# A change to a kernel

A Trainium2 kernel in raw Bass. Each change is traced through the code before it is run; then its result is given, and at the end why.

## The inputs

From the reference program:

~~~python
kernel_name = 'mk_xattn_ffn_d1_seqx_r8_1ece05'
~~~

The reference program's inputs, by name, type and shape:

~~~text
x: float32 [16, 256, 128]
ctx_768: float32 [16, 64, 96]
L0_xattn_Wq: float32 [128, 128]
L0_xattn_bq: float32 [128]
L0_xattn_Wk: float32 [96, 128]
L0_xattn_bk: float32 [128]
L0_xattn_Wv: float32 [96, 128]
L0_xattn_bv: float32 [128]
L0_xattn_Wo: float32 [128, 128]
L0_xattn_bo: float32 [128]
L0_ffn_gate_w: float32 [64, 128]
L0_ffn_gate_bias: float32 [64]
L0_ffn_eg_w: float32 [64, 64, 128]
L0_ffn_eu_w: float32 [64, 64, 128]
L0_ffn_ed_w: float32 [64, 128, 64]
L0_ffn_sg_w: float32 [128, 128]
L0_ffn_su_w: float32 [128, 128]
L0_ffn_sd_w: float32 [128, 128]
~~~

## The kernel

This version passes the check below. Parts that the changes do not touch are left out, as marked.

~~~python
from contextlib import ExitStack
import numpy as np
import concourse.bass as bass
from concourse import mybir
F32 = mybir.dt.float32
BF16 = mybir.dt.bfloat16
I32 = mybir.dt.int32
U32 = mybir.dt.uint32
ALU = mybir.AluOpType
ACT = mybir.ActivationFunctionType
AX = mybir.AxisListType
P = 128
B = 16
TPB = 2
TOK = TPB * P
KV = 64
D = 128
DC = 96
NH = 16
DH = D // NH
HP = NH // 2
VW = 32
RG = 4
HR = NH // RG
CHUNK = 2 * TOK
E = 64
INTER = 64
G = 8
TOPK = 6
QUAD = 4
SLOTS = 4
PAGES = E + B * TOK * TOPK // P
NQ = PAGES // QUAD
CODE, EXPERT, WEIGHT = D, D + 1, D + 2
PC = D + 3
FILL = B * TOK * TOPK // P // B
# ... lines 37 to 39 left out
NO_CODE = 1000000
SCALE = 1.0 / float(np.sqrt(DH))
# ... lines 42 to 51 stand in the diff
            return ctx.enter_context(nc.sbuf_tensor(name, shape, dt))
        def ps(name, cols):
            return ctx.enter_context(nc.psum_tensor(name, [P, cols], F32))
        def sem(name):
            return ctx.enter_context(nc.semaphore(name))
        bank_s = ps("bank_s", RG * CHUNK)
        bank_q = ps("bank_q", 512)
        bank_o = ps("bank_o", 512)
        bank_r = ps("bank_r", 512)
# ... lines 61 to 70 left out
        xb = sb("xb", [P, B * TPB, D])
        ident = sb("ident", [P, P])
        before = sb("before", [P, P])
        before_h = sb("before_h", [P, P], BF16)
        ones_h = sb("ones_h", [P, P], BF16)
        head_mask = sb("head_mask", [P, NH])
        mask_r = sb("mask_r", [P, HR])
        pick = sb("pick", [P, HR, KV])
        iota_e = sb("iota_e", [P, E])
        zeros = sb("zeros", [P, E])
# ... lines 81 to 84 left out
        bq_s = sb("bq_s", [D, 1])
        bqs_s = sb("bqs_s", [D, 1])
        bk_s = sb("bk_s", [D, 1])
        bv_s = sb("bv_s", [D, 1])
        bv_rep = sb("bv_rep", [D, P])
        bo_s = sb("bo_s", [P, D])
        bias_s = sb("bias_s", [P, D])
# ... lines 92 to 98 stand in the diff
        raw_w = sb("raw_w", [P, 6, P])
        st1 = sb("st1", [P, TPB, 6])
# ... lines 101 to 113 stand in the diff
        minus_max_t = sb("minus_max_t", [P, TOK])
        p_t = sb("p_t", [P, RG, CHUNK])
# ... lines 116 to 119 left out
        xn2 = [sb(f"xn2_{i}", [P, TPB, D]) for i in range(2)]
        x2_t = sb("x2_t", [P, TOK])
        sig = sb("sig", [P, TPB, E])
        score = sb("score", [P, TPB, E])
# ... lines 124 to 128 left out
        top = sb("top", [P, TPB, 8])
        top_at = sb("top_at", [P, TPB, 8], U32)
# ... lines 131 to 153 stand in the diff
        digits = sb("digits", [1, QUAD])
        expert_i = [sb(f"expert_i{j}", [1, 1], I32) for j in range(SLOTS)]
        y_s = [sb(f"y_s{j}", [P, QUAD, D]) for j in range(SLOTS)]
        pxt = [sb(f"pxt{j}", [P, QUAD * P]) for j in range(2)]
        s_act = sb("s_act", [P, QUAD, INTER])
        h_s = [sb(f"h_s{j}", [P, QUAD, INTER]) for j in range(2)]
# ... lines 160 to 166 left out
        x_first, x_rest, const_in, gate_in = sem("x_first"), sem("x_rest"), sem("const_in"), sem("gate_in")
        ctx_in, raw_in, prefilled = sem("ctx_in"), sem("raw_in"), sem("prefilled")
        values_zeroed = sem("values_zeroed")
        silu_loaded = sem("silu_loaded")
        zeroed, made, halved, empty_ready = sem("zeroed"), sem("made"), sem("halved"), sem("empty_ready")
# ... lines 172 to 187 stand in the diff
        scattered = [sem(f"scattered{t}") for t in range(TPB)]
        wgu_done, wgu_ready, wd_done, wd_ready = sem("wgu_done"), sem("wgu_ready"), sem("wd_done"), sem("wd_ready")
        page_in = [sem(f"page_in{j}") for j in range(SLOTS)]
        y_out = [sem(f"y_out{j}") for j in range(SLOTS)]
        pxt_done, pxt_ready, gu_done, act_ready, h_ready = sem("pxt_done"), sem("pxt_ready"), sem("gu_done"), sem("act_ready"), sem("h_ready")
        ht_done, ht_ready, y_done, y_ready = sem("ht_done"), sem("ht_ready"), sem("y_done"), sem("y_ready")
        sh_gate, sh_silu, sh_up, sh_ready, sh_done, sh_added = (sem("sh_gate"), sem("sh_silu"), sem("sh_up"), sem("sh_ready"),
                                                                sem("sh_done"), sem("sh_added"))
        ys_in = [sem(f"ys_in{j}") for j in range(SLOTS)]
        empty_zeroed, added, summed, out_done = sem("empty_zeroed"), sem("added"), sem("summed"), sem("out_done")
# ... lines 198 to 209 left out
        def stages(b):
            return 0 <= b + 2 < B, b + 1 < B, 0 <= b < B, 1 <= b <= B, 2 <= b <= B + 1, 3 <= b
        def phase1(body):
            for b in range(-1, 4):
                body(b, b % 2)
            return range(4, B - 4, 2), range(B - 4, B + 3)
        block = ctx.enter_context(nc.Block())
        @block.sync
        def _(sp):
# ... lines 219 to 248 left out
            sp.dma_start(raw_w[:, 4, :], sd).then_inc(raw_in, 16)
            sp.wait_ge(empty_ready, 1)
# ... lines 251 to 256 left out
            for b in range(4, B - 1):
                load_batch(b)
                prefill(b + 4)
            sp.wait_ge(wd_done, B)
            load_raw(B - 1)
            prefill(FILLS - 2)
            prefill(FILLS - 1)
            for t in range(TPB):
                sp.wait_ge(scattered[t], 16 * TOPK * B)
            def load_quads(i, first):
                for j in range(SLOTS):
                    q = i * SLOTS + j
                    if not first:
                        sp.wait_ge(code_ready, q - SLOTS + 1)
                    sp.dma_start(pg[j][:, :, :], quad_v[bass.ds(q, 1), :, :, :].rearrange(
# ... lines 272 to 275 left out
            for j in range(SLOTS):
                sp.wait_ge(y_out[j], 16 * QUAD * NQ // SLOTS)
            sp.wait_ge(gu_done, NQ)
            def load_results(i, first):
                for j in range(SLOTS):
                    n = i * SLOTS + j
                    if not first:
                        sp.wait_ge(summed, n - SLOTS + 1)
                    sp.dma_start(ys[j], ys_v[:, bass.ds(n * 2, 2), :, :]).then_inc(ys_in[j], 16)
            load_results(0, True)
            for i in range(1, B // SLOTS):
                load_results(i, False)
            sp.wait_ge(out_done, 16 * B)
        @block.gpsimd
        def _(pool):
            pool.memset(ident[:, :], 0.0).then_inc(zeroed, 1)
# ... lines 292 to 298 stand in the diff
            pool.wait_ge(zeroed, 3)
            pool.affine_select(out=ident[:, :], in_=ident[:, :], compare_op=ALU.not_equal, fill=1.0, base=0,
                               pattern=[[-1, P]], channel_multiplier=1).then_inc(made, 1)
            pool.affine_select(out=before[:, :], in_=before[:, :], compare_op=ALU.is_ge, fill=0.0, base=-1,
                               pattern=[[1, P]], channel_multiplier=-1).then_inc(made, 1)
            pool.affine_select(out=head_mask[:, :], in_=head_mask[:, :], compare_op=ALU.is_ge, fill=0.0, base=0,
                               pattern=[[-DH, NH]], channel_multiplier=1).then_inc(halved, 1)
            pool.wait_ge(halved, 1)
            pool.affine_select(out=head_mask[:, :], in_=head_mask[:, :], compare_op=ALU.is_ge, fill=0.0, base=DH - 1,
# ... lines 308 to 380 stand in the diff
                    pool.wait_ge(code_ready, q + 1)
                    pool.wait_ge(y_ready, q + 1)
                    for g in range(QUAD):
                        pool.indirect_dma_start(out=results[:, :], out_offset=bass.IndirectOffsetOnAxis(
                            ap=codes[j][:, g:g + 1], axis=0), in_=y_s[j][:, g, :], in_offset=None,
                            bounds_check=B * TOK * TOPK - 1, oob_is_err=False).then_inc(y_out[j], 16)
# ... lines 387 to 389 left out
        def _(act):
            def copy(dst, src):
                return act.activation(dst, src, ACT.Copy)
            def transposed_x(n):
                act.wait_ge(xt_done, n + 1)
                copy(xn_t[:, :], bank_q[:, 0:TOK]).then_inc(xts_ready, 1)
# ... lines 396 to 403 stand in the diff
                copy(x_all[:, bass.ds(n * TOK, TOK)], bank_r[:, 0:TOK]).then_inc(x2t_ready, 1)
            def transposed_max(b):
                act.wait_ge(mxt_done, b + 1)
                copy(minus_max_t[:, :], bank_s[:, RG * CHUNK - TOK:]).then_inc(mxt_ready, 1)
            def exps(b):
                if b > 0:
                    act.wait_ge(pv_done, b)
                for c in range(RG):
                    act.wait_ge(chunk_done, RG * b + c + 1)
                    act.activation(p_t[:, c, :], chunk[c], ACT.Exp).then_inc(p_ready, 1)
# ... lines 414 to 423 stand in the diff
                for h in range(2):
                    rows = slice(h * KV, (h + 1) * KV)
# ... lines 426 to 443 stand in the diff
                     bank_w[:, :].rearrange("p (u e i) -> p u e i", u=2, e=4)).then_inc(wgu_ready, 1)
            def down_weights(w):
                act.wait_ge(wd_done, w + 2)
                for a in range(2):
                    copy(w_d[:, bass.ds(4 * w, 4), :].rearrange("p (j a) h -> p j a h", a=2)[:, :, a, :],
                         bank_w[a * INTER:(a + 1) * INTER, 0:2 * P].rearrange("p (j h) -> p j h", j=2)).then_inc(wd_ready, 1)
            def body(b, side):
# ... lines 451 to 469 stand in the diff
                    copy(o_t[:, :], bank_o[:, 0:TOK]).then_inc(ot_ready, 1)
# ... lines 471 to 487 stand in the diff
            copy(sg_t[:, :], bank_w[:, 0:P]).then_inc(wgu_ready, 1)
            copy(su_t[:, :], bank_w[:, P:2 * P]).then_inc(wgu_ready, 1)
            act.wait_ge(wd_done, 1)
            copy(sd_t[:, :], bank_w[:, 0:P]).then_inc(wd_ready, 2)
            loop, last = phase1(body)
# ... lines 493 to 500 left out
            def page_result(i, j, first):
# ... lines 502 to 505 left out
                for g in range(QUAD):
                    scaled = act.activation(y_s[j][:, g, :], bank_o[:, g * D:(g + 1) * D], ACT.Identity,
                                            scale=scales[j][:, g:g + 1])
# ... lines 509 to 540 left out
        def _(dve):
# ... lines 542 to 559 left out
            def aggregate(st, mv, mv_done):
                for t in range(TPB):
                    dve.bn_aggr(mv[:, t, :], st[:, t, :]).then_inc(mv_done, 1)
# ... lines 563 to 566 left out
            def routing(n, fillers):
                at = {}
                def chained(name, ins):
                    at[name] = len(at) + 1
                    ins.then_inc(route, 1)
                def after(name):
                    dve.wait_ge(route, n * ROUTE_STEPS + at[name])
# ... lines 574 to 589 stand in the diff
                after("groups")
                filler()
                for t in range(TPB):
                    chained(("top_groups", t), dve.max(grp_top[:, t, :], grp[:, t, :]))
                filler()
# ... lines 595 to 616 left out
                after(("chosen", 1))
                dve.tensor_scalar(chosen[:, :, :], msk_rep[:, :, 0:E], TAKEN, None, ALU.is_lt).then_inc(chosen_ready, 1)
                after("divisor")
                chained("factor", dve.reciprocal(wsum[:, :], wsum[:, :]))
                after("factor")
# ... lines 622 to 677 stand in the diff
                dve.reciprocal(rsum[:, :].rearrange("p (a v) -> p a v", v=2), pv[:, :, :, DH]).then_inc(rsum_done, 1)
            def divide_by_sum(b):
                dve.wait_ge(rsum_done, b + 1)
                dve.tensor_tensor(o_s[:, :, :].rearrange("p (a v) d -> p a v d", v=2), pv[:, :, :, 0:DH],
                                  rsum[:, :].rearrange("p (a v) -> p a v", v=2).unsqueeze(3).to_broadcast([P, TPB * HP, 2, DH]),
                                  ALU.mult).then_inc(o_ready, 1)
            def add_attention(b):
                dve.wait_ge(wo_done, b + 1)
                xt = xb[:, bass.ds(TPB * b, TPB), :]
                dve.tensor_tensor(xt, bank_o[:, TOK:2 * TOK].rearrange("p (t h) -> p t h", h=D), xt, ALU.add).then_inc(x2_done, 1)
            def residual_stats(n):
                for t in range(TPB):
                    stats(n, t, st2, st2_done)
            def first_stats(n, t):
# ... lines 692 to 697 stand in the diff
                    dve.wait_ge(scores_done, b + 1)
                    for j in range(TPB):
                        maxima(b, j)
                if s3:
# ... lines 702 to 730 stand in the diff
                    step()
            dve.wait_ge(x_first, 16)
            for t in range(TPB):
# ... lines 734 to 742 stand in the diff
            dve.wait_ge(values_zeroed, 2)
            for i in range(2):
                dve.memset(v_s[i][0:KV, :, DH:DH + 1], 1.0)
                dve.memset(v_s[i][KV:P, :, 2 * DH + 1:2 * DH + 2], 1.0)
            dve.wait_ge(x_rest, 16)
            dve.wait_ge(mv1_done, TPB)
            for t in range(TPB):
                stats(1, t, st1, st1_done)
            loop, last = phase1(body)
# ... lines 752 to 811 left out
        def _(pe):
            def transposes(outs, ins, done):
                for o, i in zip(outs, ins):
                    k = i.shape[0]
                    last = pe.transpose(o, i, ident[0:k, 0:k])
                last.then_inc(done, 1)
            def mm(dst, w, v):
                return pe.matmul(dst, w, v, start=True, stop=True)
# ... lines 820 to 826 left out
            def project(n):
# ... lines 828 to 830 left out
                mm(bank_q[:, TOK + KV:TOK + KV + D], ctx_t[:, :], wv_s[:, :]).then_inc(qkv_done, 1)
            def transpose_x2(n, side):
                pe.wait_ge(xn2_ready, TPB * (n + 1))
                pe.wait_ge(ranks_ready, n)
                transposes([bank_r[:, t * P:(t + 1) * P] for t in range(TPB)], [xn2[side][:, t, :] for t in range(TPB)], x2t_done)
            def logits(n):
                pe.wait_ge(x2t_ready, 2 * (n + 1))
                for t in range(TPB):
                    last = mm(bank_r[:, TOK + t * E:TOK + (t + 1) * E], x2_t[:, t * P:(t + 1) * P], gw_t[:, :])
# ... lines 840 to 848 stand in the diff
                transposes([bank_w[:, i * P:(i + 1) * P] for i in range(len(slots))], [raw_w[:, s, :] for s in slots], wgu_done)
            def down_weights(w):
                pe.wait_ge(wgu_ready, w + 2)
# ... lines 852 to 858 stand in the diff
                    for r in range(RG):
                        rows = slice(r * VW, (r + 1) * VW)
                        last = mm(chunk[r][:, j * TOK:(j + 1) * TOK], q_t[b % 2][rows, j * P:(j + 1) * P], k_exp[b % 2][rows, :])
                last.then_inc(scores_done, 1)
# ... lines 863 to 885 left out
            def values(b):
                pe.wait_ge(p_ready, RG * (b + 1))
                for a in range(HP):
                    j, half = a % RG, a // RG
                    last = mm(bank_o[j * VW:(j + 1) * VW, half * TOK:(half + 1) * TOK], v_s[b % 2][:, a, :],
                              p_t[:, a // 2, (a % 2) * TOK:(a % 2 + 1) * TOK])
                last.then_inc(pv_done, 1)
            def transpose_back(b):
                pe.wait_ge(raw_ready, b + 1)
                transposes([bank_o[:, i * P:(i + 1) * P] for i in range(2 * TPB)],
                           [o_raw[:, i % 2, (i // 2) * P:(i // 2 + 1) * P] for i in range(2 * TPB)], back_done)
            def body(b, side):
                s0, s1, s2, so, s3, s4 = stages(b)
                if s1:
                    transpose_x(b + 1)
                if so:
                    pe.wait_ge(vblk_ready, 2 * b)
# ... lines 903 to 918 stand in the diff
                if so:
                    pe.wait_ge(o_ready, b)
                    o_flat = o_s[:, :, :].rearrange("p h d -> p (h d)")
                    transposes([bank_o[:, t * P:(t + 1) * P] for t in range(TPB)],
                               [o_flat[:, t * P:(t + 1) * P] for t in range(TPB)], ot_done)
                if s1:
                    scores(b + 1)
                if so:
                    pe.wait_ge(ot_ready, b)
                    for t in range(TPB):
                        y = bank_o[:, TOK + t * D:TOK + (t + 1) * D]
                        pe.matmul(y, ident[:, :], bias_s[:, :], start=True, stop=False)
                        last = pe.matmul(y, o_t[:, t * P:(t + 1) * P], wo_s[:, :], start=False, stop=True)
                    last.then_inc(wo_done, 1)
                if s2:
                    gate_up_weights(b + 1, (0, 1, 2, 3))
                    down_weights(b + 1)
# ... lines 936 to 945 left out
            loop, last = phase1(body)
# ... lines 947 to 959 left out
            def gate_up(q, j, e):
                pe.wait_ge(pxt_ready, q + 1)
                for g in range(QUAD):
                    last = mm(gu_ps[j % 2][:, g * P:(g + 1) * P], pxt[j % 2][:, g * P:(g + 1) * P],
# ... lines 964 to 971 left out
            def down(q, j, e, first):
# ... lines 973 to 975 left out
                for g in range(QUAD):
                    last = mm(bank_o[:, g * D:(g + 1) * D], h_t[j % 2][:, g, :],
# ... lines 978 to 1033 left out
    args.append(nc.dram_tensor("pages", (PAGES * P, PC), F32, kind="Internal").ap())
# ... lines 1035 to 1037 left out
~~~

## The check

Each version is built for the chip and then run in the instruction-level simulator with its race detector on. The run must end, and the outputs must be finite and agree with the reference within bounds. A version can fail by a data race, a semaphore race, a deadlock, NaN or inf, wrong values, a read of memory that it has not written, or a refusal by the build. The simulator fills memory that was never written with NaN and refuses most reads of bytes that still belong to an earlier tile.

## Change 1, to the kernel above

~~~diff
--- before.py
+++ after.py
@@ -42,10 +42,10 @@
 EPS = 1e-5
 BIG = 3.0e38
 TAKEN = -1.0e38
-ROUTE_STEPS = 20
-PLACE_STEPS = 21
+ROUTE_STEPS = 18
+PLACE_STEPS = 30
 NCONST = 9
-MADE = 12
+MADE = 13
 def build(nc, x, ctx_rows, wq, bq, wk, bk, wv, bv, wo, bo, gate_w, gate_bias, eg, eu, ed, sg, su, sd, out, pages, results):
     with ExitStack() as ctx:
         def sb(name, shape, dt=F32):
@@ -92,7 +92,8 @@
         gw_t = sb("gw_t", [D, E])
         gw_raw = sb("gw_raw", [E, D])
         gb_s = sb("gb_s", [P, E])
-        eps_s = sb("eps_s", [P, 2 * TPB])
+        gb_half = sb("gb_half", [P, E])
+        bkm_s = sb("bkm_s", [P, HR])
         minus_half = sb("minus_half", [P, 2 * TPB])
         empty = sb("empty", [P, FILL, PC])
         ctx_s = sb("ctx_s", [P, DC])
@@ -101,13 +102,13 @@
         mv = sb("mv", [P, 2 * TPB, 2])
         mv1, mv2 = mv[:, 0:TPB, :], mv[:, TPB:, :]
         ve = sb("ve", [P, 2 * TPB])
+        nmr = [sb(f"nmr{i}", [P, 2 * TPB]) for i in range(2)]
         rstd = [sb(f"rstd{i}", [P, 2 * TPB]) for i in range(2)]
         st2 = sb("st2", [P, TPB, 6])
         xn = sb("xn", [P, TPB, D])
         xn_t = sb("xn_t", [P, TOK])
         ctx_t = sb("ctx_t", [DC, P])
         q_t = [sb(f"q_t{i}", [P, TOK]) for i in range(2)]
-        k_t = sb("k_t", [P, KV])
         k_exp = [sb(f"k_exp{i}", [P, HR * KV]) for i in range(2)]
         v_s = [sb(f"v_s{i}", [P, HP, VW]) for i in range(2)]
         minus_max = sb("minus_max", [P, TPB, P])
@@ -131,23 +132,27 @@
         wsum = sb("wsum", [P, TPB])
         weight = sb("weight", [P, TPB, TOPK])
         chosen = sb("chosen", [P, TPB, E], BF16)
-        ranks = sb("ranks", [P, 2, TPB, E])
+        ranks = sb("ranks", [P, TPB + 1, E])
         fill = sb("fill", [P, E])
         base2 = sb("base2", [P, E])
         next_page = [sb(f"next_page{t}", [P, E]) for t in range(TPB)]
-        rank = sb("rank", [P, E])
+        rank = sb("rank", [P, TPB, E])
         filled_to = sb("filled_to", [P, E])
+        full = sb("full", [P, E])
         opens = sb("opens", [P, E])
+        first = sb("first", [P, E])
         jump = sb("jump", [P, E])
-        jumped = sb("jumped", [P, E])
-        row = sb("row", [P, E])
+        jumped = sb("jumped", [P, TPB, E])
+        row = sb("row", [P, TPB, E])
         move = sb("move", [P, E])
         picked = sb("picked", [P, TOPK, E])
-        expert_f = [sb(f"expert_f{t}", [P, TOPK]) for t in range(TPB)]
-        place = [sb(f"place{t}", [P, TOPK]) for t in range(TPB)]
-        place_i = [sb(f"place_i{t}", [P, TOPK], I32) for t in range(TPB)]
-        payload = [sb(f"payload{t}", [P, TOPK, PC]) for t in range(TPB)]
-        pg = [sb(f"pg{j}", [P, QUAD, PC]) for j in range(SLOTS)]
+        expert_f = sb("expert_f", [P, TPB, TOPK])
+        place = sb("place", [P, TPB, TOPK])
+        place_i = [[sb(f"place_i{i}_{t}", [P, TOPK], I32) for t in range(TPB)] for i in range(2)]
+        pg_all = sb("pg", [P, SLOTS * QUAD, PC])
+        pg = [pg_all[:, j * QUAD:(j + 1) * QUAD, :] for j in range(SLOTS)]
+        payload = [buf.rearrange("p (t k) c -> p t k c", t=TPB)
+                   for buf in (sb("payload", [P, TPB * TOPK, PC])[:, :, :], pg_all[:, 0:TPB * TOPK, :])]
         codes = [sb(f"codes{j}", [P, QUAD], I32) for j in range(SLOTS)]
         scales = [sb(f"scales{j}", [P, QUAD]) for j in range(SLOTS)]
         digit = sb("digit", [1, QUAD])
@@ -172,16 +177,16 @@
         dve_made, bvrep_ready, bias_done, bias_ready = sem("dve_made"), sem("bvrep_ready"), sem("bias_done"), sem("bias_ready")
         gwt_done, gwt_ready = sem("gwt_done"), sem("gwt_ready")
         st1_done, mv1_done, st2_done, mv2_done = sem("st1_done"), sem("mv1_done"), sem("st2_done"), sem("mv2_done")
-        ve_done, rstd_done = sem("ve_done"), sem("rstd_done")
-        xc_ready, xn_ready, xt_done, xts_ready = sem("xc_ready"), sem("xn_ready"), sem("xt_done"), sem("xts_ready")
-        qkv_done, k_ready, q_ready = sem("qkv_done"), sem("k_ready"), sem("q_ready")
+        ve_done, rstd_done, nmr_done = sem("ve_done"), sem("rstd_done"), sem("nmr_done")
+        xn_ready, xt_done, xts_ready = sem("xn_ready"), sem("xt_done"), sem("xts_ready")
+        qkv_done, q_ready = sem("qkv_done"), sem("q_ready")
         kexp_ready, vblk_ready = sem("kexp_ready"), sem("vblk_ready")
         scores_done, mx_done, mxt_done, mxt_ready = sem("scores_done"), sem("mx_done"), sem("mxt_done"), sem("mxt_ready")
         chunk_done, p_ready, pv_done = sem("chunk_done"), sem("p_ready"), sem("pv_done")
         raw_ready, back_done = sem("raw_ready"), sem("back_done")
         rsum_done, o_ready, ot_done, ot_ready = sem("rsum_done"), sem("o_ready"), sem("ot_done"), sem("ot_ready")
         wo_done, x2_done = sem("wo_done"), sem("x2_done")
-        x2c_ready, xn2_ready, x2t_done, x2t_ready = sem("x2c_ready"), sem("xn2_ready"), sem("x2t_done"), sem("x2t_ready")
+        xn2_ready, x2t_done, x2t_ready = sem("xn2_ready"), sem("x2t_done"), sem("x2t_ready")
         logit_done, sig_ready, route, chosen_ready = sem("logit_done"), sem("sig_ready"), sem("route"), sem("chosen_ready")
         ranks_done, ranks_ready, placed = sem("ranks_done"), sem("ranks_ready"), sem("placed")
         payload_x, place_ready, code_ready, digits_done, packed = sem("payload_x"), sem("place_ready"), sem("code_ready"), sem("digits_done"), sem("packed")
@@ -292,7 +297,6 @@
             pool.memset(before[:, :], 1.0).then_inc(zeroed, 1)
             pool.memset(head_mask[:, :], 1.0).then_inc(zeroed, 1)
             pool.memset(zeros[:, :], 0.0).then_inc(made, 1)
-            pool.memset(eps_s[:, :], EPS).then_inc(made, 1)
             pool.memset(minus_half[:, :], -0.5).then_inc(made, 1)
             pool.memset(grp[:, :, G:], BIG).then_inc(made, 1)
             pool.memset(msk[:, :, E:], BIG).then_inc(made, 1)
@@ -308,73 +312,45 @@
                                pattern=[[DH, NH]], channel_multiplier=-1).then_inc(made, 1)
             pool.iota(iota_e[:, :], [[1, E]], base=0, channel_multiplier=0,
                       allow_small_or_imprecise_dtypes=True).then_inc(made, 1)
-            pool.iota(base2[:, :], [[P, E]], base=2 * P, channel_multiplier=0,
+            pool.iota(base2[:, :], [[P, E]], base=P, channel_multiplier=0,
                       allow_small_or_imprecise_dtypes=True).then_inc(made, 1)
-            for t in range(TPB):
-                pool.iota(payload[t][:, :, CODE].bitcast(I32), [[1, TOPK]], base=t * P * TOPK - TOK * TOPK,
-                          channel_multiplier=TOPK).then_inc(made, 1)
+            for i in range(2):
+                for t in range(TPB):
+                    pool.iota(payload[i][:, t, :, CODE].bitcast(I32), [[1, TOPK]], base=(t * P + (i - 2) * TOK) * TOPK,
+                              channel_multiplier=TOPK).then_inc(made, 1)
             for i in range(2):
                 pool.memset(v_s[i][:, :, :], 0.0).then_inc(values_zeroed, 1)
-            def inverse_deviations(b, side, first, after):
-                part = slice(first, after)
-                pool.tensor_tensor(ve[:, part], mv[:, part, 1], eps_s[:, part], ALU.add).then_inc(ve_done, 1)
+            def inverse_deviations(b):
+                s0, s1, s2, so, s3, s4 = stages(b)
+                part = slice(0 if s0 else TPB, 2 * TPB if s3 else TPB)
                 pool.wait_ge(ve_done, b + 3)
-                pool.tensor_tensor(rstd[side][:, part], ve[:, part], minus_half[:, part], ALU.pow).then_inc(rstd_done, 1)
-            def centre(n, dst, part, centred):
-                pool.tensor_tensor(dst[:, :, :], xb[:, bass.ds(TPB * n, TPB), :], mv[:, part, 0:1].to_broadcast([P, TPB, D]),
-                                   ALU.subtract).then_inc(centred, 1)
-            of_x, of_x2 = slice(0, TPB), slice(TPB, 2 * TPB)
-            def expand_k(n):
-                pool.wait_ge(k_ready, n + 1)
-                pool.tensor_tensor(k_exp[n % 2][:, :].rearrange("p (h k) -> p h k", k=KV),
-                                   k_t[:, :].unsqueeze(1).to_broadcast([P, HR, KV]),
-                                   mask_r[:, :].unsqueeze(2).to_broadcast([P, HR, KV]),
-                                   ALU.mult).then_inc(kexp_ready, 1)
+                if s0 and b > -1:
+                    pool.wait_ge(xn_ready, TPB * (b + 1))
+                if b > 3:
+                    pool.wait_ge(xn2_ready, TPB * min(b - 3, B))
+                pool.tensor_tensor(rstd[b % 2][:, part], ve[:, part], minus_half[:, part], ALU.pow).then_inc(rstd_done, 1)
             def wait_payload(n, t):
                 pool.wait_ge(place_ready, TPB * n + t + 1)
                 pool.wait_ge(payload_x, TPB * n + t + 1)
                 pool.wait_ge(prefilled, 16 * (n + FILLS_AHEAD))
-            def scatter(t, ks=range(TOPK)):
-                for k in ks:
+            def scatter(n, t):
+                wait_payload(n, t)
+                for k in range(TOPK):
                     pool.indirect_dma_start(out=pages[:, :], out_offset=bass.IndirectOffsetOnAxis(
-                        ap=place_i[t][:, k:k + 1], axis=0), in_=payload[t][:, k, :],
+                        ap=place_i[n % 2][t][:, k:k + 1], axis=0), in_=payload[n % 2][:, t, k, :],
                         in_offset=None).then_inc(scattered[t], 16)
-            def body(b, side):
+            def body(b):
                 s0, s1, s2, so, s3, s4 = stages(b)
-                if s3:
-                    pool.wait_ge(mv2_done, TPB * (b - 1))
-                    if not isinstance(b, int) or b >= 4:
-                        pool.wait_ge(payload_x, TPB * (b - 3))
-                    centre(b - 2, xn2[side], of_x2, x2c_ready)
-                if s0:
-                    pool.wait_ge(mv1_done, TPB * (b + 3))
-                    pool.wait_ge(xt_done, b + 2)
+                if b >= 4:
+                    scatter(b - 4, 0)
+                if b == 4:
+                    scatter(b - 4, 1)
                 if s0 or s3:
-                    inverse_deviations(b, side, 0 if s0 else TPB, 2 * TPB if s3 else TPB)
-                if s3:
-                    pool.wait_ge(rstd_done, b + 3)
-                    pool.wait_ge(x2c_ready, b - 1)
-                    pool.tensor_tensor(xn2[side][:, :, :], xn2[side][:, :, :],
-                                       rstd[side][:, of_x2].unsqueeze(2).to_broadcast([P, TPB, D]), ALU.mult).then_inc(xn2_ready, TPB)
-                if s0:
-                    centre(b + 2, xn, of_x, xc_ready)
-                if s1:
-                    expand_k(b + 1)
-                if s4:
-                    wait_payload(b - 3, 0)
-                    scatter(0)
-                    wait_payload(b - 3, 1)
-                    scatter(1)
-            pool.wait_ge(dve_made, 1)
-            pool.wait_ge(mv1_done, TPB)
-            inverse_deviations(-2, 0, 0, TPB)
-            centre(0, xn, of_x, xc_ready)
-            loop, last = phase1(body)
-            for b in range(loop.start, loop.stop, loop.step):
-                body(b, 0)
-                body(b + 1, 1)
-            for b in last:
-                body(b, b % 2)
+                    inverse_deviations(b)
+                if b > 4:
+                    scatter(b - 4, 1)
+            for b in range(-2, B + 4):
+                body(b)
             def quads(i):
                 for j in range(SLOTS):
                     q = i * SLOTS + j
@@ -396,8 +372,10 @@
                 copy(ctx_t[:, :], bank_q[0:DC, TOK:TOK + P]).then_inc(xts_ready, 1)
             def evacuate_qk(n):
                 act.wait_ge(qkv_done, n + 1)
-                act.activation(k_t[:, :], bank_q[:, TOK:TOK + KV], ACT.Identity, bias=bk_s[:, 0:1]).then_inc(k_ready, 1)
                 act.activation(q_t[n % 2][:, :], bank_q[:, 0:TOK], ACT.Identity, bias=bqs_s[:, 0:1], scale=SCALE).then_inc(q_ready, 1)
+                for i in range(HR):
+                    act.activation(k_exp[n % 2][:, i * KV:(i + 1) * KV], bank_q[:, TOK:TOK + KV], ACT.Identity,
+                                   bias=bkm_s[:, i:i + 1], scale=mask_r[:, i:i + 1]).then_inc(kexp_ready, 1)
             def transposed_x2(n):
                 act.wait_ge(x2t_done, n + 1)
                 copy(x2_t[:, :], bank_r[:, 0:TOK]).then_inc(x2t_ready, 1)
@@ -414,10 +392,10 @@
             def copy_raw(b):
                 act.wait_ge(pv_done, b + 1)
                 copy(o_raw[:, :, :].rearrange("p s q -> p (s q)"), bank_o[:, :]).then_inc(raw_ready, 1)
-            def sigmoid_exp(n):
+            def half_tanh(n):
                 act.wait_ge(logit_done, n + 1)
-                act.activation(sig[:, :, :].rearrange("p t e -> p (t e)"), bank_r[:, TOK:TOK + TPB * E], ACT.Exp,
-                               scale=-1.0).then_inc(sig_ready, 1)
+                act.activation(sig[:, :, :].rearrange("p t e -> p (t e)"), bank_r[:, TOK:TOK + TPB * E], ACT.Tanh,
+                               scale=0.5).then_inc(sig_ready, 1)
             def evacuate_v(n):
                 if n > 1:
                     act.wait_ge(pv_done, n - 1)
@@ -426,18 +404,27 @@
                     copy(v_s[n % 2][rows, :, h * (DH + 1):h * (DH + 1) + DH],
                          bank_q[rows, TOK + KV:TOK + KV + D].rearrange("p (a h d) -> p a h d", h=2, d=DH)[
                              :, :, h, :]).then_inc(vblk_ready, 1)
-            def scale_x(n, side):
-                act.wait_ge(xc_ready, n + 1)
+            def normalise(n, tile, dst, side, at, done):
+                act.wait_ge(nmr_done, at + 3)
                 for t in range(TPB):
-                    act.activation(xn[:, t, :], xn[:, t, :], ACT.Identity, scale=rstd[side][:, t:t + 1]).then_inc(xn_ready, 1)
+                    c = tile + t
+                    act.activation(dst[:, t, :], xb[:, TPB * n + t, :], ACT.Identity, bias=nmr[side][:, c:c + 1],
+                                   scale=rstd[side][:, c:c + 1]).then_inc(done, 1)
+            def normalise_x(n, side):
+                normalise(n, 0, xn, side, n - 2, xn_ready)
+            def normalise_x2(n, side):
+                if n >= 2:
+                    act.wait_ge(payload_x, TPB * (n - 1))
+                normalise(n, TPB, xn2[side], side, n + 2, xn2_ready)
             def copy_ranks(n):
                 act.wait_ge(ranks_done, n + 1)
-                act.wait_ge(placed, PLACE_STEPS * TPB * n)
-                copy(ranks[:, :, :, :].rearrange("p a t e -> p (a t e)"), bank_r[:, 0:TOK]).then_inc(ranks_ready, 1)
+                act.wait_ge(placed, PLACE_STEPS * n)
+                copy(ranks[:, :, :].rearrange("p a e -> p (a e)"), bank_r[:, 0:(TPB + 1) * E]).then_inc(ranks_ready, 1)
             def fill_payload(n, side, t):
                 act.wait_ge(xn2_ready, TPB * n + t + 1)
-                act.wait_ge(scattered[t], 16 * TOPK * n)
-                copy(payload[t][:, :, 0:D], xn2[side][:, t, :].unsqueeze(1).to_broadcast([P, TOPK, D])).then_inc(payload_x, 1)
+                if n >= 2:
+                    act.wait_ge(scattered[t], 16 * TOPK * (n - 1))
+                copy(payload[n % 2][:, t, :, 0:D], xn2[side][:, t, :].unsqueeze(1).to_broadcast([P, TOPK, D])).then_inc(payload_x, 1)
             def gate_up_weights(w):
                 act.wait_ge(wgu_done, w + 2)
                 copy(w_gu[:, bass.ds(4 * w, 4), :].rearrange("p e (u i) -> p u e i", u=2),
@@ -451,19 +438,21 @@
                 s0, s1, s2, so, s3, s4 = stages(b)
                 if s1:
                     transposed_x(b + 1)
+                if s4:
+                    copy_ranks(b - 3)
                 if so:
                     copy_raw(b - 1)
                 if s2:
                     transposed_max(b)
-                if s4:
-                    copy_ranks(b - 3)
                 if s1:
                     evacuate_qk(b + 1)
                 if s2:
                     exps(b)
                 if s4:
                     fill_payload(b - 3, 1 - side, 0)
+                    fill_payload(b - 3, 1 - side, 1)
                 if s3:
+                    normalise_x2(b - 2, side)
                     transposed_x2(b - 2)
                 if so:
                     act.wait_ge(ot_done, b)
@@ -471,17 +460,15 @@
                 if s1:
                     evacuate_v(b + 1)
                 if s3:
-                    sigmoid_exp(b - 2)
-                if s4:
-                    fill_payload(b - 3, 1 - side, 1)
+                    half_tanh(b - 2)
                 if s0:
-                    scale_x(b + 2, side)
+                    normalise_x(b + 2, side)
                 if s2:
                     gate_up_weights(b)
                     down_weights(b)
             act.wait_ge(gwt_done, 1)
             copy(gw_t[:, :], bank_r[:, 0:E]).then_inc(gwt_ready, 1)
-            scale_x(0, 0)
+            normalise_x(0, 0)
             act.wait_ge(dve_made, 2)
             act.wait_ge(const_in, 16 * NCONST)
             act.wait_ge(wgu_done, 1)
@@ -574,16 +561,10 @@
                 def filler():
                     if fillers:
                         fillers.pop(0)()
-                flat = lambda t: t[:, :, :].rearrange("p t e -> p (t e)")
                 dve.wait_ge(sig_ready, n + 1)
-                chained("one_more", dve.tensor_scalar(flat(sig), flat(sig), 1.0, None, ALU.add))
-                filler()
-                after("one_more")
-                chained("sigmoid", dve.reciprocal(flat(score), flat(sig)))
-                filler()
-                after("sigmoid")
-                chained("score", dve.tensor_tensor(score[:, :, :], score[:, :, :],
-                                                   gb_s[:, :].unsqueeze(1).to_broadcast([P, TPB, E]), ALU.add))
+                chained("score", dve.scalar_tensor_tensor(out=score[:, :, :], in0=sig[:, :, :], scalar=0.5,
+                                                          in1=gb_half[:, :].unsqueeze(1).to_broadcast([P, TPB, E]),
+                                                          op0=ALU.mult, op1=ALU.add))
                 after("score")
                 chained("groups", dve.tensor_reduce(grp[:, :, 0:G], score[:, :, :].rearrange("p t (g e) -> p t g e", g=G),
                                                     AX.X, ALU.max))
@@ -622,56 +603,69 @@
                 chained("weight", dve.tensor_tensor(weight[:, :, :], top[:, :, 8 - TOPK:8],
                                                     wsum[:, :].unsqueeze(2).to_broadcast([P, TPB, TOPK]), ALU.mult))
                 assert len(at) == ROUTE_STEPS
-            def find_places(n, t):
-                at = {}
-                base = PLACE_STEPS * (TPB * n + t)
-                def chained(name, ins):
-                    at[name] = len(at) + 1
-                    ins.then_inc(placed, 1)
-                def after(name):
-                    dve.wait_ge(placed, base + at[name])
+            places_at = {}
+            def place_step(n, name, ins):
+                places_at.setdefault(name, len(places_at) + 1)
+                ins.then_inc(placed, 1)
+            def after_place_step(n, name):
+                dve.wait_ge(placed, PLACE_STEPS * n + places_at[name])
+            def find_rows(n):
+                chained = lambda name, ins: place_step(n, name, ins)
+                after = lambda name: after_place_step(n, name)
+                pay = payload[n % 2]
+                both = lambda t: t[:, :].unsqueeze(1).to_broadcast([P, TPB, E])
                 dve.wait_ge(ranks_ready, n + 1)
-                if not (isinstance(n, int) and n == 0 and t == 0):
-                    dve.wait_ge(placed, base - TOPK)
-                chained("filled_to", dve.tensor_tensor(filled_to[:, :], ranks[:, 1, t, :], fill[:, :], ALU.add))
-                chained("rank", dve.tensor_tensor(rank[:, :], ranks[:, 0, t, :], fill[:, :], ALU.add))
-                dve.wait_ge(scattered[t], 16 * TOPK * n)
-                chained("expert", dve.tensor_copy(payload[t][:, :, EXPERT].bitcast(U32), top_at[:, t, 8 - TOPK:8]))
-                chained("expert_f", dve.tensor_copy(expert_f[t][:, :], top_at[:, t, 8 - TOPK:8]))
+                if n > 0:
+                    dve.wait_ge(placed, PLACE_STEPS * n)
+                chained("filled_to", dve.tensor_tensor(filled_to[:, :], ranks[:, TPB, :], fill[:, :], ALU.add))
+                chained("rank", dve.tensor_tensor(rank[:, :, :], ranks[:, 0:TPB, :], both(fill), ALU.add))
+                if n >= 2:
+                    for t in range(TPB):
+                        dve.wait_ge(scattered[t], 16 * TOPK * (n - 1))
+                chained("expert", dve.tensor_copy(pay[:, :, :, EXPERT].bitcast(U32), top_at[:, :, 8 - TOPK:8]))
                 after("filled_to")
-                chained("opens", dve.tensor_scalar(opens[:, :], filled_to[:, :], float(P), None, ALU.is_gt))
-                chained("weight", dve.tensor_copy(payload[t][:, :, WEIGHT], weight[:, t, :]))
-                code = payload[t][:, :, CODE].bitcast(I32)
-                chained("code", dve.tensor_scalar(code, code, TOK * TOPK, None, ALU.add))
+                chained("full", dve.tensor_scalar(full[:, :], filled_to[:, :], float(P), None, ALU.is_gt))
+                chained("expert_f", dve.tensor_copy(expert_f[:, :, :], top_at[:, :, 8 - TOPK:8]))
                 after("rank")
-                chained("row_here", dve.scalar_tensor_tensor(out=row[:, :], in0=rank[:, :], scalar=-2.0 * P, in1=base2[:, :],
-                                                             op0=ALU.add, op1=ALU.add))
+                chained("row_here", dve.scalar_tensor_tensor(out=row[:, :, :], in0=rank[:, :, :], scalar=-float(P),
+                                                             in1=both(base2), op0=ALU.add, op1=ALU.add))
+                after("full")
+                chained("opens", dve.scalar_tensor_tensor(out=opens[:, :], in0=filled_to[:, :], scalar=2.0 * P, in1=full[:, :],
+                                                          op0=ALU.is_gt, op1=ALU.add))
+                chained("weight", dve.tensor_copy(pay[:, :, :, WEIGHT], weight[:, :, :]))
                 after("opens")
-                chained("pages", dve.tensor_tensor_scan(next_page[t][:, :], opens[:, :], zeros[:, :],
-                                                        next_page[1 - t][:, E - 1:E], ALU.add, ALU.add))
+                chained("pages", dve.tensor_tensor_scan(next_page[n % 2][:, :], opens[:, :], zeros[:, :],
+                                                        next_page[1 - n % 2][:, E - 1:E], ALU.add, ALU.add))
                 chained("fill", dve.scalar_tensor_tensor(out=fill[:, :], in0=opens[:, :], scalar=-float(P),
                                                          in1=filled_to[:, :], op0=ALU.mult, op1=ALU.add))
                 after("pages")
-                chained("jump", dve.scalar_tensor_tensor(out=jump[:, :], in0=next_page[t][:, :], scalar=float(P),
+                chained("first", dve.tensor_tensor(first[:, :], next_page[n % 2][:, :], opens[:, :], ALU.subtract))
+                code = pay[:, :, :, CODE].bitcast(I32)
+                chained("code", dve.tensor_scalar(code, code, 2 * TOK * TOPK, None, ALU.add))
+                after("first")
+                chained("jump", dve.scalar_tensor_tensor(out=jump[:, :], in0=first[:, :], scalar=float(P),
                                                          in1=base2[:, :], op0=ALU.mult, op1=ALU.subtract))
+                chained("on", dve.scalar_tensor_tensor(out=base2[:, :], in0=opens[:, :], scalar=float(P), in1=base2[:, :],
+                                                       op0=ALU.mult, op1=ALU.add))
                 after("jump")
-                chained("jumped", dve.scalar_tensor_tensor(out=jumped[:, :], in0=rank[:, :], scalar=float(P), in1=jump[:, :],
-                                                           op0=ALU.is_ge, op1=ALU.mult))
-                chained("move", dve.scalar_tensor_tensor(out=move[:, :], in0=jump[:, :], scalar=float(P), in1=opens[:, :],
-                                                         op0=ALU.add, op1=ALU.mult))
+                chained("jumped", dve.scalar_tensor_tensor(out=jumped[:, :, :], in0=rank[:, :, :], scalar=float(P),
+                                                           in1=both(jump), op0=ALU.is_ge, op1=ALU.mult))
+                chained("move", dve.tensor_tensor(move[:, :], jump[:, :], full[:, :], ALU.mult))
                 after("jumped")
-                chained("row", dve.tensor_tensor(row[:, :], row[:, :], jumped[:, :], ALU.add))
+                chained("row", dve.tensor_tensor(row[:, :, :], row[:, :, :], jumped[:, :, :], ALU.add))
                 after("move")
                 chained("base2", dve.tensor_tensor(base2[:, :], base2[:, :], move[:, :], ALU.add))
-                after("row")
+            def pick_rows(n, t):
+                if t == 0:
+                    after_place_step(n, "row")
                 for k in range(TOPK):
-                    chained(("pick", k), dve.scalar_tensor_tensor(
-                        out=picked[:, k, :], in0=iota_e[:, :], scalar=expert_f[t][:, k:k + 1], in1=row[:, :],
-                        op0=ALU.is_equal, op1=ALU.mult, accum_out=place[t][:, k:k + 1]))
-                assert len(at) == PLACE_STEPS
+                    place_step(n, ("pick", t, k), dve.scalar_tensor_tensor(
+                        out=picked[:, k, :], in0=iota_e[:, :], scalar=expert_f[:, t, k:k + 1], in1=row[:, t, :],
+                        op0=ALU.is_equal, op1=ALU.mult, accum_out=place[:, t, k:k + 1]))
+                assert t == 0 or len(places_at) == PLACE_STEPS
             def places_to_int(n, t):
-                dve.wait_ge(placed, PLACE_STEPS * (TPB * n + t + 1))
-                dve.tensor_copy(place_i[t][:, :], place[t][:, :]).then_inc(place_ready, 1)
+                after_place_step(n, ("pick", t, TOPK - 1))
+                dve.tensor_copy(place_i[n % 2][t][:, :], place[:, t, :]).then_inc(place_ready, 1)
             pv = bank_o[:, :].rearrange("p (a e) -> p a e", e=VW)[:, :, 0:2 * (DH + 1)].rearrange("p a (v e) -> p a v e", e=DH + 1)
             def sum_inverse(b):
                 dve.wait_ge(back_done, b + 1)
@@ -692,6 +686,22 @@
                 if t == 0:
                     dve.wait_ge(mv1_done, TPB * n)
                 stats(n, t, st1, st1_done)
+            def deviations(b):
+                s0, s1, s2, so, s3, s4 = stages(b)
+                part = slice(0 if s0 else TPB, 2 * TPB if s3 else TPB)
+                if s0:
+                    dve.wait_ge(mv1_done, TPB * (b + 3))
+                if s3:
+                    dve.wait_ge(mv2_done, TPB * (b - 1))
+                if b > -2:
+                    dve.wait_ge(rstd_done, b + 2)
+                dve.tensor_scalar(ve[:, part], mv[:, part, 1], EPS, None, ALU.add).then_inc(ve_done, 1)
+            def shifts(b):
+                s0, s1, s2, so, s3, s4 = stages(b)
+                part = slice(0 if s0 else TPB, 2 * TPB if s3 else TPB)
+                dve.wait_ge(rstd_done, b + 3)
+                dve.scalar_tensor_tensor(out=nmr[b % 2][:, part], in0=mv[:, part, 0], scalar=-1.0, in1=rstd[b % 2][:, part],
+                                         op0=ALU.mult, op1=ALU.mult).then_inc(nmr_done, 1)
             def body(b, side):
                 s0, s1, s2, so, s3, s4 = stages(b)
                 if s2:
@@ -702,29 +712,36 @@
                     dve.wait_ge(x2_done, b - 1)
                     residual_stats(b - 2)
                     dve.wait_ge(st2_done, TPB * (b - 1))
-                    dve.wait_ge(rstd_done, b + 2)
+                if s0 or s3:
+                    dve.wait_ge(nmr_done, b + 2)
                 if s0:
                     dve.wait_ge(st1_done, TPB * (b + 3))
-                    dve.wait_ge(xc_ready, b + 2)
                 if s3:
                     aggregate(st2, mv2, mv2_done)
                 if s0:
                     aggregate(st1, mv1, mv1_done)
+                if s0 or s3:
+                    deviations(b)
                 if s4:
-                    find_places(b - 3, 0)
+                    find_rows(b - 3)
                 if so:
                     sum_inverse(b - 1)
                 if s4:
-                    places_to_int(b - 3, 0)
+                    pick_rows(b - 3, 0)
                 if so:
                     divide_by_sum(b - 1)
                 if s4:
-                    find_places(b - 3, 1)
+                    places_to_int(b - 3, 0)
+                if s0 or s3:
+                    shifts(b)
+                if s4:
+                    pick_rows(b - 3, 1)
                 nothing = lambda: None
-                fillers = [(lambda: places_to_int(b - 3, 1)) if s4 else nothing, nothing,
-                           (lambda: add_attention(b - 1)) if so else nothing, nothing]
-                if not isinstance(b, int) or b + 3 < B:
+                fillers = [nothing, (lambda: places_to_int(b - 3, 1)) if s4 else nothing]
+                if b + 3 < B:
                     fillers += [lambda: first_stats(b + 3, 0), nothing, lambda: first_stats(b + 3, 1)]
+                if so:
+                    fillers += [lambda: add_attention(b - 1)]
                 if s3:
                     routing(b - 2, fillers)
                 for step in fillers:
@@ -734,9 +751,13 @@
                 stats(0, t, st1, st1_done)
             dve.wait_ge(st1_done, TPB)
             aggregate(st1, mv1, mv1_done)
+            deviations(-2)
             dve.tensor_copy(before_h[:, :], before[:, :])
+            shifts(-2)
             dve.wait_ge(const_in, 16 * NCONST)
-            dve.tensor_scalar(bqs_s[:, :], bq_s[:, :], SCALE, None, ALU.mult).then_inc(dve_made, 1)
+            dve.tensor_scalar(bqs_s[:, :], bq_s[:, :], SCALE, None, ALU.mult)
+            dve.tensor_scalar(gb_half[:, :], gb_s[:, :], 0.5, None, ALU.add)
+            dve.tensor_scalar(bkm_s[:, :], mask_r[:, :], bk_s[:, 0:1], None, ALU.mult).then_inc(dve_made, 1)
             dve.tensor_scalar(bv_rep[:, :], wo_s[:, :], 0.0, bv_s[:, 0:1], ALU.mult, ALU.add).then_inc(bvrep_ready, 1)
             dve.wait_ge(bias_done, 1)
             dve.tensor_tensor(bias_s[:, :], bank_o[:, 0:D], bo_s[:, :], ALU.add).then_inc(bias_ready, 1)
@@ -840,9 +861,11 @@
                 last.then_inc(logit_done, 1)
             def count_choosers(n):
                 pe.wait_ge(chosen_ready, n + 1)
-                m = chosen[:, :, :].rearrange("p t e -> p (t e)")
-                mm(bank_r[:, 0:TPB * E], before_h[:, :], m)
-                mm(bank_r[:, TPB * E:2 * TPB * E], ones_h[:, :], m).then_inc(ranks_done, 1)
+                mm(bank_r[:, 0:E], before_h[:, :], chosen[:, 0, :])
+                pe.matmul(bank_r[:, E:2 * E], before_h[:, :], chosen[:, 1, :], start=True, stop=False)
+                pe.matmul(bank_r[:, E:2 * E], ones_h[:, :], chosen[:, 0, :], start=False, stop=True)
+                pe.matmul(bank_r[:, 2 * E:3 * E], ones_h[:, :], chosen[:, 0, :], start=True, stop=False)
+                pe.matmul(bank_r[:, 2 * E:3 * E], ones_h[:, :], chosen[:, 1, :], start=False, stop=True).then_inc(ranks_done, 1)
             def gate_up_weights(w, slots):
                 pe.wait_ge(raw_in, 48 * (w + 1))
                 pe.wait_ge(wd_ready, 2 * w)
@@ -852,7 +875,7 @@
                 transposes([bank_w[:, i * P:(i + 1) * P] for i in range(2)], [raw_w[:, 4 + i, :] for i in range(2)], wd_done)
             def scores(b):
                 pe.wait_ge(q_ready, b + 1)
-                pe.wait_ge(kexp_ready, b + 1)
+                pe.wait_ge(kexp_ready, HR * (b + 1))
                 if b > 0:
                     pe.wait_ge(p_ready, RG * b)
                 for j in range(TPB):
@@ -903,16 +926,16 @@
                     if b > 1:
                         pe.wait_ge(x2_done, b - 1)
                     values(b - 1)
+                if s4:
+                    count_choosers(b - 3)
+                if so:
+                    transpose_back(b - 1)
                 if s2:
                     transpose_max(b)
-                if s4:
-                    count_choosers(b - 3)
                 if s1:
                     project(b + 1)
                 if s2:
                     shifted_scores(b)
-                if so:
-                    transpose_back(b - 1)
                 if s3:
                     transpose_x2(b - 2, side)
                     logits(b - 2)
~~~

### Trace

1. The diff, hunk by hunk.
 - Constants: ROUTE_STEPS 18, PLACE_STEPS 30, MADE 13.
 - Buffers: eps_s and k_t go; gb_half, bkm_s, nmr[2], full, first arrive; ranks becomes [P,3,E]; rank, row, jumped gain a TPB dim; place_i is doubled; pg becomes one tile, and payload[1] aliases pg_all[:, 0:12].
 - Semaphores: nmr_done arrives; xc_ready, k_ready, x2c_ready go.
 - Pool: eps memset removed, four payload iotas, only pow and scatters remain.
 - ACT: k_exp by HR activations, tanh for the sigmoid, normalise by scale and bias, payload filled per parity.
 - DVE: routing loses two steps, find_rows/pick_rows, deviations, shifts, setup for gb_half and bkm_s.
 - PE: count_choosers accumulates in bank_r, kexp_ready wait times HR, body order.

2. MADE counts. Before: zeros, eps, minus_half, grp, msk, ident, before, head_mask, iota_e, base2, two payload iotas give 12 printed. After: minus eps, plus two iotas, 13. Consistent with MADE = 13.

3. ROUTE_STEPS: one_more and sigmoid go, 20 to 18. PLACE_STEPS: filled_to, rank, expert, full, expert_f, row_here, opens, weight, pages, fill, first, code, jump, on, jumped, move, row, base2 are 18; 12 picks give 30. Both asserts hold.

4. Who fills ve and rstd? `deviations(-2)`: s0 true (0<=0<16), s3 false, part 0:2, waits mv1_done 2, ve_done reaches 1. Pool at b=-2 waits ve_done 1, rstd_done 1. `shifts(-2)` waits rstd_done 1, nmr_done 1. ACT `normalise(0,...,at=-2)` waits nmr_done 1. Later b: ve_done b+3, all consistent while s0 or s3 holds; b up to B+1=17 has s3: stages order is s0, s1, s2=0<=b<B, so=1<=b<=B, s3=2<=b<=B+1, s4=3<=b. At b=17, s3 holds; at 18 neither, and all three skip. Closed.

5. Does rstd[b%2] get overwritten while being read? Pool at b waits xn_ready 2(b+1), meaning normalise_x(b) finished, which ran at body b-2 with the same side. xn2: waits 2*min(b-3,B); normalise_x2 at body b-2 has n=b-4, whose count is 2(b-3). Both readers are done. The DVE shifts(b-2) reader of rstd: it increments nmr_done before normalise, which precedes xn_ready. For b in 14, 15, s0 is false at 14; s0's columns are no longer written. nmr[b%2] is written by shifts after rstd_done b+3, hence transitively after the same ACT reads. At b=0, xn_ready waits 2. Closed.

6. mv overwritten while shifts reads it? aggregate at b waits nmr_done b+2, equal to shifts(b-1). At b=-1 that is 1. ve overwritten: deviations waits rstd_done b+2. Closed. st2/st1: residual_stats writes st2 while the previous aggregate reads; the lines of `stats` are left out, but the earlier aggregate is followed by deviations waiting mv2_done on the same queue. Closed.

7. xn overwrite: the old Pool waited xt_done b+2 before centring. Now ACT normalise_x(n) writes xn at body b=n-2; its earlier reader is PE transpose of x(n-1), xt_done n. ACT at body b runs `transposed_x(b+1)`, which waits xt_done b+2 = n. It precedes normalise_x on the same queue. At b=-2, first write. At b=-1, s1 true, transposed_x(0) waits xt_done 1. Closed.

8. xn2[side] write for n: readers are PE transpose_x2(n-2) and fill_payload(n-2). ACT waits payload_x 2(n-1), closing fill; transposed_x2(n-2) on ACT earlier waited x2t_done n-1. Closed. Input xb: x2 from add_attention; normalise waits nmr_done n+5, after residual_stats, after x2_done. Closed.

9. ACT/PE order and deadlock. PE body: transpose_x(b+1), values(b-1), count_choosers(b-3), transpose_back, transpose_max, project, shifted_scores, transpose_x2(b-2). count_choosers needs chosen from routing(b-3) in DVE body b-1. ACT copy_ranks(b-3) comes after transposed_x and before copy_raw; values(b-1) needs p_ready from ACT exps(b-1) of the previous body. copy_ranks waits placed 30(b-3): find_rows/pick_rows(b-4) in DVE body b-1. DVE body b-1's routing(b-3) needs sig from ACT body b-1. No cycle there. transpose_max needs DVE maxima, the first part of body b. transpose_back needs copy_raw. ACT transposed_max then follows.
 ACT normalise_x2(b-2) waits nmr_done b+3, from shifts(b) in DVE body b, which sits after find_rows (needs copy_ranks, earlier on ACT), sum_inverse (transpose_back, before), pick_rows, divide_by_sum. None needs a later ACT item. transposed_x2(b-2) needs PE transpose_x2, which comes after shifted_scores, which needs mxt_ready. Fine. ACT ot_ready: PE needs o_ready, given by DVE before shifts.
 fill_payload(b-3) waits scattered 96(n-1) for n-2: Pool scatter(n-2, t=1) occurs at Pool body n+2 with b>4 after inverse_deviations(n+2). ACT body for fill n is n+3, so pow(n+2) is already required. Pool's scatter waits place_ready, prefilled. Prefill comes from SP; load_batch lines are left out.

10. Pool pow(b) sits after scatter(b-4,0), whose place and payload came in body b-1. place_ready for t=1 comes from routing's filler in DVE body b-1. At b=4, scatter(0,0) and (0,1). Range up to B+3=19: scatter(15). Body 18 on DVE: s4, n=15; routing is absent at 18, but `for step in fillers: step()` runs places_to_int. Closed.

11. Payload alias: payload[1] is pg_all rows 0..11, pg[0..2]. load_quads runs after SP waits `scattered[t]` 1536, which covers all batches, so pg loads come after the scatter reads. DVE writes, e.g. "code", precede scatter through place_ready on the same queue. All payload columns D..D+2 are written by find_rows. Closed. CODE starts at (t*128-512)*6 for i=0 plus 2*256*6=3072 gives t*768; i=1 gives 1536+t*768. Correct. The ALU is fp32; values are small.
 place waits: pick_rows(n+1,0) overwrites place[:,0] after places_to_int(n,0) read, behind find_rows(n+1)'s wait for `placed` at 30(n+1), whose last pick follows that read on the DVE queue; DVE places_to_int(n,1) precedes many waited steps. Closed.

12. Placement arithmetic. Initially base2=128+128e. row_here = rank-128+base2 = rank+128e when on first page. next_page before is presumably E-1 or 63; memset of next_page is unseen. opens is full + (filled>256). next_page is an inclusive scan; first = next_page - opens. Previously jump = next_page*128 - base2 where base2=256+page*128 and inclusive next for opens=1; so next_page is the inclusive page plus a bias. Old row after jump: rank-256+base2+next*128-base2 = rank-256+128*next, and it must equal new*128+rank-128, so next = new+1. The scan thus starts at 64 pages used, next = used count. New: first = used count before this expert = new page number; jump = 128*first - base2, row = rank-128+128*first; for rank 128..255 that gives 128*new + rank-128. Correct; rank>=256 runs on to the next page, contiguous since opens=2. base2 update: on gives base2+128*opens, plus full*jump: jump used old base2, so 128*first+128*opens. Needed: last page index first+opens-1, base2=128+128*page = 128*(first+opens). Correct.
 Fill = filled - 128*opens; old fill semantics: filled=128 not opened (is_gt), rank>=128 jumps; consistent. filled max 127 or 128+256=384: opens needs >128 and >256: max 2. Correct.
 Is "jump" versus "on" a hazard: jump reads base2, and "on" writes base2 next without wait, a write after read on the same engine; likely harmless here. "base2" reads after move; move is step later than on, and waiting a later count covers it.

13. count_choosers: ranks[1] = before of tile 1 plus total of tile 0; ranks[2] = totals. Groups open in sequence, each completing before the next start; `start` clears bits only. Bank_r columns 0:192. Reader transposed_x2's bank_r 0:256 and logits at 256: PE's count_choosers writes bank_r; ACT sig read of logits and x2 copy precede chosen. transpose_x2 waits ranks_ready n; at body b n=b-2, ranks_ready b-2 is copy_ranks(b-3). Closed. Bank conflict with ACT: sig_ready precedes chosen_ready. Closed.

14. k_exp: bias bkm = mask*bk, scale mask: mask*(k+bk). Correct. Setup: dve_made 1 instead of... dve_made is waited as `act.wait_ge(dve_made, 2)` before and after. Earlier incrementers: bqs_s gave 1, another is unseen. Now bqs_s has no increment and the last bkm_s gives it. In-order queue, but completion: the Trainium skill calls the queue strict FIFO and drains between ops.ACT waits for 2, and completion of the last op implies the earlier two. mask_r is read on DVE and its writer is on a left-out line; the waits on st1_done and mv1_done by later DVE ops stand in between if the writer is at the top of that queue.
 Reordering q before k: transpose_x(n+1) could overwrite the k columns of bank_q early, but PE's `scores(b+1)` waits kexp_ready 4(b+2) before the next body. k_exp's old readers, shifted_scores(b-1), are covered by chunk_done in exps(b-1).

15. Score value: 0.5*tanh(x/2)+0.5+gate bias equals sigmoid+bias, from `gb_half = gb_s + 0.5`. The Trainium skill lists exp and tanh in one table set, so no function is missing.

16. add_attention moves to the last filler. values(b) waits x2_done before it overwrites bank_o, and the DVE's routing(b-2) needs only sig from ACT, which follows ot_ready. No cycle. Leftover fillers always run.

17. Forecast: counts, arithmetic and buffer parities agree. The riskiest new access is payload[1] lying in pg, closed by `sp.wait_ge(scattered[t], 16 * TOPK * B)` before load_quads. The residue is mask_r's unseen writer. A pass is expected.

Verdict before the run: it passes the check (chance of passing: 80 in 100).

### Result

The version failed with a semaphore race.

~~~text
SemaphoreRace: DVE (I-4106) waits for semaphore $163 scattered0 >= 96, which can be met by Pool (I-428) (incremented it to 16), Pool (I-431) (incremented it to 32), Pool (I-434) (incremented it to 48), Pool (I-437) (incremented it to 64), Pool (I-440) (incremented it to 80), Pool (I-443) (incremented it to 96) and also by Pool (I-474) (incremented it to 112), Pool (I-477) (incremented it to 128), Pool (I-480) (incremented it to 144), Pool (I-483) (incremented it to 160), Pool (I-486) (incremented it to 176), Pool (I-489) (incremented it to 192): on hardware the wait may pass after either.
~~~

## Trying a fix

The message puts DVE's wait for scattered0 >= 96 against two groups of six increments by Pool: 16 to 96 and 112 to 192. The wait is `16 * TOPK * (n - 1)` in `find_rows(2)`, meant for batch 0. Doubling the payload lets Pool issue `scatter(1, 0)` before that wait passes. Its increments follow neither the wait nor the completion of batch 0's DMAs, so a mixture can reach 96 while `payload[0]` is still being read. `fill_payload` has the same slip on ACT, and so has t = 1. A repair can count each buffer's scatters apart: one semaphore per parity and tile, with `n // 2` earlier batches awaited. Then `scatter(n, t)` follows both waits through `place_ready` and `payload_x`. Making Pool wait between batches would give up the overlap of two batches' scatters. SP must await all four totals.

~~~diff
--- before.py
+++ after.py
@@ -191,5 +191,5 @@
         ranks_done, ranks_ready, placed = sem("ranks_done"), sem("ranks_ready"), sem("placed")
         payload_x, place_ready, code_ready, digits_done, packed = sem("payload_x"), sem("place_ready"), sem("code_ready"), sem("digits_done"), sem("packed")
-        scattered = [sem(f"scattered{t}") for t in range(TPB)]
+        scattered = [[sem(f"scattered{i}_{t}") for t in range(TPB)] for i in range(2)]
         wgu_done, wgu_ready, wd_done, wd_ready = sem("wgu_done"), sem("wgu_ready"), sem("wd_done"), sem("wd_ready")
         page_in = [sem(f"page_in{j}") for j in range(SLOTS)]
@@ -268,5 +268,6 @@
             prefill(FILLS - 1)
             for t in range(TPB):
-                sp.wait_ge(scattered[t], 16 * TOPK * B)
+                for i in range(2):
+                    sp.wait_ge(scattered[i][t], 16 * TOPK * (B // 2))
             def load_quads(i, first):
                 for j in range(SLOTS):
@@ -339,5 +340,5 @@
                     pool.indirect_dma_start(out=pages[:, :], out_offset=bass.IndirectOffsetOnAxis(
                         ap=place_i[n % 2][t][:, k:k + 1], axis=0), in_=payload[n % 2][:, t, k, :],
-                        in_offset=None).then_inc(scattered[t], 16)
+                        in_offset=None).then_inc(scattered[n % 2][t], 16)
             def body(b):
                 s0, s1, s2, so, s3, s4 = stages(b)
@@ -424,5 +425,5 @@
                 act.wait_ge(xn2_ready, TPB * n + t + 1)
                 if n >= 2:
-                    act.wait_ge(scattered[t], 16 * TOPK * (n - 1))
+                    act.wait_ge(scattered[n % 2][t], 16 * TOPK * (n // 2))
                 copy(payload[n % 2][:, t, :, 0:D], xn2[side][:, t, :].unsqueeze(1).to_broadcast([P, TOPK, D])).then_inc(payload_x, 1)
             def gate_up_weights(w):
@@ -622,5 +623,5 @@
                 if n >= 2:
                     for t in range(TPB):
-                        dve.wait_ge(scattered[t], 16 * TOPK * (n - 1))
+                        dve.wait_ge(scattered[n % 2][t], 16 * TOPK * (n // 2))
                 chained("expert", dve.tensor_copy(pay[:, :, :, EXPERT].bitcast(U32), top_at[:, :, 8 - TOPK:8]))
                 after("filled_to")
~~~

Batches 2 and 3 wait for 96 on their own semaphores, batches 4 and 5 for 192, and each of the four ends at 768. The next increment on a semaphore comes only after DVE and ACT have passed their waits. Two semaphores are added, while the change had removed three and added one. Risks are a left-out use of `scattered`, or a hidden race on `prefilled`, whose producer lines are left out; both seem less likely than a pass. Chance of passing: 85 in 100.

The patched version passed the check.

The run confirms that four semaphores, one per parity and tile, with waits of `16 * TOPK * (n // 2)` and final totals of 768, clear the race and hide no second fault that the check finds. The patched version was not run on a chip. The patch cures the fault and gives up neither the doubled payload nor its overlap. The run tested all five edits together, none alone.

## Why change 1 failed

A count identifies finished DMAs only if every increment that it does not count is ordered after the wait, or after the increments that it does count. The passing kernel had the first of these: its wait of `16 * TOPK * n`, over one payload buffer per tile, preceded batch n's own scatter.

A chip would be exposed too: the Trainium skill's DMA page says a later DMA's early engine completions can fill a shared count, so payload rows still being read could be overwritten.

The trace in hindsight. Steps 9 and 11 went wrong. Step 9 took "waits scattered 96(n-1) for n-2" only as a deadlock question. Step 11 closed the `place_i` rewrite with "after find_rows' scattered wait". Neither asked which increments could already have been issued when the wait is reached.

The printed lines answer it. `scatter(n, t)` increments `scattered[t]` for both parities, and `wait_payload(1, 0)` contains no wait on `scattered`. The threshold had also moved from n to n - 1 batches, which allows one further batch outstanding.

Step 11's closing of `pg` against `payload[1]` stands, because 1536 is the full total of 16 batches and no other increment can stand in; in the patched version the same total is split into 768 per parity. Step 17 placed the remaining risk at `mask_r`'s writer, which is not what the message reports.

To carry over. When a change lets more DMAs be outstanding on one semaphore, as double-buffering their source does, check whether an uncounted DMA can raise it before the wait passes and before the counted DMAs have finished. If one can, the count does not show which DMA finished.
